# A change to a kernel

A Trainium2 kernel in raw Bass. Each change is traced through the code before it is run; then its result is given, and at the end why.

## The inputs

From the reference program:

~~~python
kernel_name = 'mk_recurrent_d1_jaxref_r2_e43003'
_drawn_inputs = setup_inputs
def setup_inputs(seed: int=0):
    np.random.seed(seed)
    _w = jnp.asarray
    def _L0_attn_setup():
        import jax, jax.numpy as jnp
        import numpy as np
        B, C, L = (64, 256, 2048)
        key = jax.random.key(seed)
        x = jax.random.normal(key, (B, C, L), dtype=jnp.float32)
        return {'x': x}
    _L0_attn_in = _L0_attn_setup()
    def _L0_ffn_setup():
        import jax, jax.numpy as jnp
        import numpy as np
        def sparsemax(z):
            E = z.shape[-1]
            z_sorted = -jnp.sort(-z, axis=-1)
            z_cum = jnp.cumsum(z_sorted, axis=-1)
            k = jnp.arange(1, E + 1, dtype=z.dtype)
            support = 1.0 + k * z_sorted > z_cum
            k_z = jnp.sum(support, axis=-1, keepdims=True)
            tau_sum = jnp.take_along_axis(z_cum, k_z.astype(jnp.int32) - 1, axis=-1)
            tau = (tau_sum - 1.0) / k_z.astype(z.dtype)
            return jnp.maximum(z - tau, 0.0)
        key = jax.random.key(seed)
        ks = jax.random.split(key, 6)
        B, S, D_IN, D_OUT, E, R = (8, 1024, 2048, 2048, 8, 16)
        x = jax.random.normal(ks[0], (B, S, D_IN), dtype=jnp.float32)
        W_base = jax.random.normal(ks[1], (D_OUT, D_IN), dtype=jnp.float32) * D_IN ** (-0.5)
        b_base = jax.random.normal(ks[2], (D_OUT,), dtype=jnp.float32) * 0.01
        W_router = jax.random.normal(ks[3], (E, D_IN), dtype=jnp.float32) * D_IN ** (-0.5)
        b_router = jnp.zeros((E,), dtype=jnp.float32)
        lora_A = jax.random.normal(ks[4], (E, D_IN, R), dtype=jnp.float32) * D_IN ** (-0.5)
        lora_B = jnp.zeros((E, R, D_OUT), dtype=jnp.float32)
        return {'x': x, 'W_base': W_base, 'b_base': b_base, 'W_router': W_router, 'b_router': b_router, 'lora_A': lora_A, 'lora_B': lora_B}
    _L0_ffn_in = _L0_ffn_setup()
    _d = {'L0_attn_x': _L0_attn_in['x'], 'L0_ffn_W_base': _L0_ffn_in['W_base'], 'L0_ffn_b_base': _L0_ffn_in['b_base'], 'L0_ffn_W_router': _L0_ffn_in['W_router'], 'L0_ffn_b_router': _L0_ffn_in['b_router'], 'L0_ffn_lora_A': _L0_ffn_in['lora_A'], 'L0_ffn_lora_B': _L0_ffn_in['lora_B']}
    _x0 = _d['L0_attn_x']
    _d['L0_attn_x'] = jax.random.normal(jax.random.fold_in(jax.random.key(seed), 1), (2, 2048, 2048), dtype=_x0.dtype)
    del _x0
    return _d
def setup_inputs(seed=0):
    import zlib
    import numpy as np
    out = dict(_drawn_inputs(seed))
    spreads = {'L0_ffn_b_router': (0.0, 0.658), 'L0_ffn_lora_B': (0.0, 0.1)}
    factors = {'L0_ffn_b_base': 8.0}
    for name, (base, spread) in spreads.items():
        noise = np.random.default_rng([zlib.crc32(name.encode()), seed]).standard_normal(out[name].shape)
        drawn = base * np.exp(spread * noise) if base else spread * noise
        out[name] = jnp.asarray(drawn.astype(out[name].dtype))
    for name, factor in factors.items():
        out[name] = (out[name] * factor).astype(out[name].dtype)
    return out
~~~

## The kernel

This version passes the check below. Parts that the changes do not touch are left out, as marked.

~~~python
def build(nc, x, W, b_base, Wr, b_router, lora_A, lora_B, out, g_dram):
    from contextlib import ExitStack
    import concourse.bass as bass
    from concourse import mybir
    F32, F16, BF16, U32 = mybir.dt.float32, mybir.dt.float16, mybir.dt.bfloat16, mybir.dt.uint32
    ALU = mybir.AluOpType
    ACT = mybir.ActivationFunctionType
    AX = mybir.AxisListType
    ds = bass.ds
    P = 128
    _, C, L = x.shape
    O = W.shape[0]
    E, _, R = lora_A.shape
    ER = E * R
    KB = L // P
    CH = 512
    NQ = L // CH
    BPQ = CH // P
    HALF = KB // 2
    PAIRS = C // P
    AUG = ER + E
    XS = 2.0 ** 8
    EPS = 1e-5
    AHEAD = 1
    EXP = 1 << 23
    B_PAIRS = 8
    B_STATS = PAIRS // B_PAIRS
    D_STEPS = B_PAIRS
    D_PAIRS = (PAIRS - B_PAIRS) // D_STEPS
    B_TILES = 2 * B_PAIRS
    WT = O // P
    IT_A, IT_R, IT_AT, IT_W = 0, 1, 2, 3
    ITEMS = IT_W + WT
    G_X0 = 0
    G_A = G_X0 + 4
    G_X1 = G_A + 4
    G_AT = G_X1 + 4
    G_W = G_AT + 4
    G_X2 = G_W + 4 * WT
    TB = G_X2 - 4 * 2
    HB = TB - 4
    PX = 8
    xr = x.rearrange("b c l -> (b c) l")
    outr = out.rearrange("b c l -> (b c) l")
    with ExitStack() as ctx:
        def sb(name, shape, dt):
            return ctx.enter_context(nc.sbuf_tensor(name, shape, dt))
        def sem(name):
            return ctx.enter_context(nc.semaphore(name))
# ... lines 50 to 60 left out
        xc = sb("xc", [P, 2, CH], F32)
# ... lines 62 to 67 left out
        pair_tab = sb("pair_tab", [P, 2, 2, 2], F32)
        bn = sb("bn", [P, 2, NQ, 6], F32)
        mv = sb("mv", [P, 2, 2], F32)
        vare = sb("vare", [P, 2], F32)
# ... lines 72 to 102 left out
        xo = [work[:, (2 + k) * CH:(3 + k) * CH] for k in range(2)]
        na = [work[:, (4 + k) * CH:(5 + k) * CH] for k in range(2)]
        gx = [work[:, (6 + k) * CH:(7 + k) * CH] for k in range(2)]
        ones = sb("ones", [P, P], F32)
        zb = [ctx.enter_context(nc.psum_tensor(f"zb{k}", [P, CH], F32)) for k in range(4)]
        tp = [ctx.enter_context(nc.psum_tensor(f"tp{k}", [P, CH], F32)) for k in range(2)]
        hb = ctx.enter_context(nc.psum_tensor("hb", [P, CH], F32))
        hwb = ctx.enter_context(nc.psum_tensor("hwb", [P, CH], F32))
        dsum = hwb[:, P:P + 2 * KB]
        s_const = sem("s_const")
        s_bias = sem("s_bias")
        s_ident = sem("s_ident")
        s_x0 = sem("s_x0")
        s_item = [sem(f"s_item{k}") for k in range(4)]
        s_ag = sem("s_ag")
        s_l1 = sem("s_l1")
        s_scaled = sem("s_scaled")
        s_at = sem("s_at")
        s_diag = sem("s_diag")
        s_zused = sem("s_zused")
        s_rt = sem("s_rt")
        s_rhi = sem("s_rhi")
        s_row = sem("s_row")
        s_rowu = sem("s_rowu")
        s_var = sem("s_var")
        s_std = sem("s_std")
        s_rstd = sem("s_rstd")
        s_xc = [sem(f"s_xc{k}") for k in range(2)]
        s_xn = sem("s_xn")
        s_tp = sem("s_tp")
        s_hi = sem("s_hi")
        s_lo = sem("s_lo")
        s_h = sem("s_h")
        s_hw = sem("s_hw")
        s_hwtp = sem("s_hwtp")
        s_hwT = sem("s_hwT")
        s_z = sem("s_z")
        s_zb = sem("s_zb")
        s_g = sem("s_g")
        s_gst = [sem(f"s_gst{k}") for k in range(2)]
        s_xp = sem("s_xp")
        s_xnp = sem("s_xnp")
        s_acc0 = sem("s_acc0")
        s_acc = sem("s_acc")
        s_dsum = sem("s_dsum")
        s_d = sem("s_d")
        s_e = sem("s_e")
        s_fin = sem("s_fin")
        s_fl = [sem(f"s_fl{k}") for k in range(2)]
        s_nrm = sem("s_nrm")
        s_out = [sem(f"s_out{k}") for k in range(2)]
        TILES_D = 2 * D_PAIRS
        early = [("early", n, q) for n in range(2) for q in range(NQ)]
        units, per_tile = [], {}
        for t in range(TILES_D):
            share = [early.pop(0) for _ in range(2 * NQ // TILES_D)]
            per_tile[t] = []
            for group in (share[0:2], share[2:3], [("tile", t, 0)], [("tile", t, 1)], share[3:] + [("tile", t, 2)],
                          [("tile", t, 3)]):
                per_tile[t].append(range(len(units), len(units) + len(group)))
                units += group
        assert not early and len(units) == TILES_D * NQ + 2 * NQ
        UNITS = len(units)
        load_count, total = [], [0, 0]
        for k, u in enumerate(units):
            total[k % 2] += 48 if u[0] == "early" else 32
            load_count.append(total[k % 2])
        fin0 = 2
        def tile_of(i, t):
            return B_TILES + TILES_D * i + t, B_PAIRS + D_PAIRS * i + t // 2, t % 2
        def next_of(j, n):
            return (j, 1) if n == 0 else (j + 1, 0)
        def rows(n, j):
            return ds(j * P + n * C, P)
        def cols(q):
            return slice(q * CH, (q + 1) * CH)
        def unit_place(i, u):
            kind, t, q = u
            if kind == "early":
                return t, i, q, None
            T, j, n = tile_of(i, t)
            return n, j, q, T
        block = ctx.enter_context(nc.Block())
        @block.sync
        def _(sp):
            for n in range(2):
                sp.dma_start(raw0[n], xr[rows(n, 0), :]).then_inc(s_x0, 16)
            sp.dma_start(stage[IT_A].rearrange("p (e v) -> p e v", e=E),
                         lora_A.rearrange("e (p k) r -> p e (k r)", p=P)).then_inc(s_item[IT_A], 16)
            sp.dma_start(stage[IT_R][0:E, :], Wr).then_inc(s_item[IT_R], 16)
            def load_chunk(T, j, n, q, group=None):
                if group is not None:
                    sp.wait_ge(s_tp, group + 1)
                sp.dma_start(xc[:, q % 2, :], xr[rows(n, j), cols(q)]).then_inc(s_xc[q % 2], 16)
            def load_w(m):
                k = (IT_W + m) % 4
                sp.dma_start(stage[k], W[m * P:(m + 1) * P, :]).then_inc(s_item[k], 16)
            load_w(0)
            sp.wait_ge(s_ag, 1)
            load_w(1)
            sp.wait_ge(s_rt, 1)
            load_w(2)
            sp.dma_start(b_lora[:, :], lora_B.rearrange("e r o -> (e r) o")).then_inc(s_const, 16)
            sp.dma_start(bias_r[:, :], b_router.rearrange("(a e) -> a e", a=1).to_broadcast([P, E]))\
                .then_inc(s_const, 16)
            for m in range(3, WT):
                sp.wait_ge(s_tp, G_AT + 4 * (m - 2))
                load_w(m)
                if m == 4:
                    sp.dma_start(bias[:, :], b_base.rearrange("(a o) -> a o", a=1).to_broadcast([P, O]))\
                        .then_inc(s_bias, 16)
                    for q in range(2):
                        load_chunk(2, 1, 0, q)
            def load_pair(p, order):
                sp.wait_ge(s_acc, AHEAD + order)
                for n in range(2):
                    sp.dma_start(xp[n], xr[rows(n, p), :]).then_inc(s_xp, 16)
            for n in range(2):
                sp.wait_ge(s_tp, G_X2 - 4 * (2 - n))
                sp.dma_start(xp[n], xr[rows(n, 1), :]).then_inc(s_xp, 16)
            load_chunk(2, 1, 0, 2, G_X2)
            load_chunk(2, 1, 0, 3, G_X2 + 1)
            def load_next(T, i, n, qs):
                nj, nn = next_of(i, n)
                for q in qs:
                    load_chunk(T + 1, nj, nn, q, TB + 4 * (T + 1) + q - 2)
            def early_pair(i, first=False):
                for n in range(2):
                    T = 2 * i + n
                    if first and n == 0:
                        load_next(T, i, n, (0, 1))
                        load_pair(0, 1)
                        load_next(T, i, n, (2, 3))
                        load_pair(2, 2)
                    else:
                        load_pair(B_STATS * i + n, B_STATS * i + n)
                        load_next(T, i, n, range(NQ))
            early_pair(1, first=True)
            with sp.Fori(2, B_PAIRS) as i:
                early_pair(i)
            for k in range(2):
                sp.wait_ge(s_gst[k], AHEAD + 16 * B_TILES * 2)
            def load_unit(i, k, ahead=0):
                n, j, q, _ = unit_place(i, units[k])
                b = k % 2
                down = ahead * P
                sp.dma_start(xa[b], xr[down:, :][rows(n, j), cols(q)]).then_inc(s_fl[b], 16)
                sp.dma_start(xo[b], xr[down:, :][rows(1 - n, j), cols(q)]).then_inc(s_fl[b], 16)
                if units[k][0] == "early":
                    sp.dma_start(gx[b], g_dram[down:, :][ds(j * P + n * B_PAIRS * P, P), cols(q)])\
                        .then_inc(s_fl[b], 16)
            def store_unit(i, k, last):
                n, j, q, _ = unit_place(i, units[k])
                sp.wait_ge(s_fin, fin0 + UNITS * i + k + 1)
                sp.dma_start(outr[rows(n, j), cols(q)], na[k % 2]).then_inc(s_out[k % 2], 16)
                if k + 2 < UNITS:
                    load_unit(i, k + 2)
                elif not last:
                    load_unit(i, k + 2 - UNITS, 1)
            sp.wait_ge(s_fin, fin0)
            load_unit(0, 0)
            load_unit(0, 1)
            def final_step(i, last=False):
                for t in range(TILES_D):
                    T, j, n = tile_of(i, t)
                    nj, nn = next_of(j, n)
                    e0, e1, f0, f1, f2, f3 = per_tile[t]
                    def load_next(q):
                        if last and t == TILES_D - 1:
                            return
                        sp.wait_ge(s_tp, TB + PX + 4 * (T + 1) + q - 1)
                        sp.dma_start(xc[:, q % 2, :], xr[rows(nn, nj), cols(q)]).then_inc(s_xc[q % 2], 16)
                    load_next(2)
                    for k in e0:
                        store_unit(i, k, last)
                    load_next(3)
                    for k in e1:
                        store_unit(i, k, last)
                    for group in (f0, f1, f2, f3):
                        for k in group:
                            store_unit(i, k, last)
            with sp.Fori(0, D_STEPS - 1) as i:
                final_step(i)
            final_step(D_STEPS - 1, last=True)
            for k in range(2):
                sp.wait_ge(s_out[k], AHEAD + 16 * D_STEPS * UNITS // 2)
        @block.gpsimd
        def _(pool):
            nc.gpsimd.memset(ident[:, :], 0.0).then_inc(s_ident, 1)
            nc.gpsimd.memset(ones[:, :], 1.0).then_inc(s_ident, 1)
            nc.gpsimd.memset(one8[:, :], 1.0).then_inc(s_ident, 1)
            for e in range(E):
                nc.gpsimd.memset(kio[:, e:e + 1], float(e + 1)).then_inc(s_ident, 1)
            for s in (s_hw, s_hwT, s_hwtp, s_z, s_acc, *s_gst, *s_out):
                nc.gpsimd.nop().then_inc(s, AHEAD)
            for tab in (mean, rs):
# ... lines 299 to 302 left out
            for n in range(2):
                pool.wait_ge(s_tp, G_X2 - 4 * n)
                nc.gpsimd.memset(acc[n], 0.0).then_inc(s_acc0, 1)
        IDENT = 6 + E
        def item_dst(w, a, m, q):
            if m >= IT_W:
                return w[:, 4 * q:4 * q + 4, (m - IT_W) * P:(m - IT_W + 1) * P]
            return a[:, 4 * q:4 * q + 4, 0:ER]
        def item_group(m):
            return G_AT if m == IT_AT else G_W + 4 * (m - IT_W)
        def x_group(T):
            return (G_X0, G_X1, G_X2)[T]
        @block.scalar
        def _(act):
            def row_sums(m, halves=(0, 1)):
                np_ = E if m == IT_R else P
                if 0 in halves:
                    if m == IT_AT:
                        act.wait_ge(s_at, 1)
                    else:
                        act.wait_ge(s_item[m % 4], 16 * (m // 4 + (m % 4 != IT_AT)))
                for h in halves:
                    part = slice(h * HALF, (h + 1) * HALF)
                    if m == IT_AT:
                        spare = a_lo[:, part, 0:ER]
                    else:
                        at = (m - IT_W if m >= IT_W else WT - 1) * P
                        spare = w_lo[0:np_, part, at:at + P]
                    nc.scalar.activation(spare, stage[m % 4][0:np_, :].rearrange("p (k c) -> p k c", k=KB)[:, part, :],
                                         ACT.Abs, accum_out=l1[0:np_, h, m:m + 1]).then_inc(s_l1, 1)
            def root():
                nc.scalar.activation(std[:, :], vare[:, :], ACT.Sqrt).then_inc(s_std, 1)
            def evacuate(dst, bank, group):
                act.wait_ge(s_tp, group + 1)
                nc.scalar.activation(dst, tp[bank][:, :].rearrange("p (k r) -> p k r", k=4), ACT.Copy)\
                    .then_inc(s_hi, 1)
            def item_hi(m):
                for q in range(4):
                    evacuate(item_dst(w_hi, a_hi, m, q), q % 2, item_group(m) + q)
                    if q % 2 == 1 and m + 2 < ITEMS:
                        row_sums(m + 2, (q // 2,))
            def hi_part(n, q, group):
                evacuate(xt_hi[:, n, 4 * q:4 * q + 4, :], q % 2, group)
            def hwT_out(T, n):
                act.wait_ge(s_hwtp, AHEAD + T + 1)
                nc.scalar.activation(hwT[:, n, :], hwb[0:ER, 0:P], ACT.Copy).then_inc(s_hwT, 1)
            def silu(count, b):
                act.wait_ge(s_zb, count + 1)
                nc.scalar.activation(zs[:, b, :], zs[:, b, :], ACT.Silu).then_inc(s_g, 1)
            def store_g(count, b, n, j, q):
                act.wait_ge(s_g, count + 1)
                act.dma_start(g_dram[ds(j * P + n * B_PAIRS * P, P), cols(q)], zs[:, b, :]).then_inc(s_gst[b], 16)
            act.wait_ge(s_var, 1)
            root()
            row_sums(IT_R)
            act.wait_ge(s_rt, 1)
            nc.scalar.activation(a_hi[:, :, ER:AUG], hb[:, 0:P].rearrange("p (k e) -> p k e", e=E), ACT.Copy)\
                .then_inc(s_rhi, 1)
            for q in range(4):
                hi_part(0, q, G_X0 + q)
            row_sums(IT_W)
            for q in range(4):
                hi_part(1, q, G_X1 + q)
            row_sums(IT_AT)
            item_hi(IT_AT)
            for m in range(IT_W, ITEMS):
                item_hi(m)
                c, place = divmod(m - IT_W - 4, 4)
                if c == 0 and place < 2:
                    hwT_out(place, place)
                if c >= 1 and place < 2:
                    silu(2 * (c - 1) + place, place)
                    store_g(2 * (c - 1) + place, place, place, 0, c - 1)
            def pair_root(p):
                act.wait_ge(s_var, p + 1)
                root()
            def pair_norm(order, scale=r2, offset=std):
                for n in range(2):
                    nc.scalar.activation(xp[n], xp[n], ACT.Identity, scale=scale[:, n:n + 1],
                                         bias=offset[:, n:n + 1]).then_inc(s_xnp, 1)
            pair_root(1)
            for n in range(2):
                silu(4 + n, n)
                store_g(4 + n, n, n, 0, 2)
            act.wait_ge(s_rstd, 2)
            pair_norm(0)
            act.wait_ge(s_z, AHEAD + 7)
            for q in range(4):
                hi_part(0, q, G_X2 + q)
            for n in range(2):
                silu(6 + n, n)
                store_g(6 + n, n, n, 0, 3)
            def early_tile(i, n, first=False, last=False):
                T = 2 * i + n
                p = B_STATS * i + n
                def hi(q):
                    hi_part(1 - n, q, TB + 4 * (T + 1) + q)
                def norm_stats():
                    pair_root(p)
                    act.wait_ge(s_rstd, p + 1)
                    pair_norm(p)
                if first:
                    act.wait_ge(s_z, AHEAD + 4 * T)
                    hi(0)
                    act.wait_ge(s_xp, 64)
                    pair_norm(1, rstd[:, :, 0], nmr[:, :, 0])
                else:
                    norm_stats()
                    act.wait_ge(s_z, AHEAD + 4 * T)
                    hi(0)
                hi(1)
                hwT_out(T, n)
                if last:
                    act.wait_ge(s_d, 1)
                    nc.scalar.activation(ex[:, :], ex[:, :], ACT.Exp).then_inc(s_e, 1)
                hi(2)
                if last:
                    load_ahead(i + 1, n, 0)
                silu(4 * T, 0)
                silu(4 * T + 1, 1)
                store_g(4 * T, 0, n, i, 0)
                store_g(4 * T + 1, 1, n, i, 1)
                hi(3)
                if last:
                    load_ahead(i + 1, n, 1)
                silu(4 * T + 2, 0)
                store_g(4 * T + 2, 0, n, i, 2)
                if first:
                    norm_stats()
                silu(4 * T + 3, 1)
                store_g(4 * T + 3, 1, n, i, 3)
            def load_ahead(j, n, q):
                act.dma_start(xc[:, q, :], xr[rows(n, j), cols(q)]).then_inc(s_xc[q], 16)
            early_tile(1, 0, first=True)
            early_tile(1, 1)
            with act.Fori(2, B_PAIRS - 1) as i:
                for n in range(2):
                    early_tile(i, n)
            early_tile(B_PAIRS - 1, 0)
            early_tile(B_PAIRS - 1, 1, last=True)
            def norm_unit(i, k):
                n, j, q, _ = unit_place(i, units[k])
                b = k % 2
                act.wait_ge(s_fl[b], total[b] * i + load_count[k])
                act.wait_ge(s_out[b], AHEAD + 16 * (UNITS // 2 * i + k // 2))
                f = pair_tab[:, 0 if units[k][0] == "early" else 1]
                nc.scalar.activation(na[b], xa[b], ACT.Identity, scale=f[:, 0, n:n + 1], bias=f[:, 1, n:n + 1])
                nc.scalar.activation(xo[b], xo[b], ACT.Identity, scale=f[:, 0, 1 - n:2 - n],
                                     bias=f[:, 1, 1 - n:2 - n]).then_inc(s_nrm, 1)
            def pair_columns(slot, j):
                act.drain()
                nc.scalar.copy(pair_tab[:, slot, 0, :], rstd[:, :, ds(j, 1)].rearrange("p n a -> p (n a)"))
                nc.scalar.copy(pair_tab[:, slot, 1, :], nmr[:, :, ds(j, 1)].rearrange("p n a -> p (n a)"))
                act.drain()
            def final_step(i, last=False):
                pair_columns(0, i)
                for t in range(TILES_D):
                    T, j, n = tile_of(i, t)
                    if n == 0:
                        pair_columns(1, j)
                    e0, e1, f0, f1, f2, f3 = per_tile[t]
                    def norms(group):
                        for k in group:
                            norm_unit(i, k)
                    def hi(q):
                        if last and t == TILES_D - 1:
                            return
                        hi_part(1 - n, q, TB + PX + 4 * (T + 1) + q)
                        if q >= 2 and not (last and t >= TILES_D - 2):
                            load_ahead(j + 1, n, q - 2)
                    norms(e0)
                    act.wait_ge(s_z, AHEAD + 4 * T)
                    hi(0)
                    norms(e1)
                    hi(1)
                    hwT_out(T, n)
                    norms(f0)
                    silu(4 * T, 0)
                    silu(4 * T + 1, 1)
                    hi(2)
                    norms(f1)
                    hi(3)
                    silu(4 * T + 2, 0)
                    norms(f2)
                    silu(4 * T + 3, 1)
                    norms(f3)
            with act.Fori(0, D_STEPS - 1) as i:
                final_step(i)
            final_step(D_STEPS - 1, last=True)
        @block.vector
        def _(dve):
            v = nc.vector
            def row_stats(src):
                for n in range(2):
                    for q in range(NQ):
                        v.bn_stats(bn[:, n, q, :], src[n][:, cols(q)])
                dve.drain()
                for n in range(2):
                    v.bn_aggr(mv[:, n, :], bn[:, n, :, :])
                dve.drain()
                v.tensor_scalar(vare[:, :], mv[:, :, 1], EPS, None, ALU.add).then_inc(s_var, 1)
            def row_tables(j, count):
                dve.wait_ge(s_std, count)
                v.reciprocal(r2[:, :], std[:, :])
                dve.drain()
                v.scalar_tensor_tensor(out=std[:, :], in0=mv[:, :, 0], scalar=-1.0, in1=r2[:, :],
                                       op0=ALU.mult, op1=ALU.mult)
                v.tensor_copy(mean[:, :, ds(j, 1)].rearrange("p n a -> p (n a)"), mv[:, :, 0])
                v.tensor_scalar(rs[:, :, ds(j, 1)].rearrange("p n a -> p (n a)"), r2[:, :], XS, None, ALU.mult)
                v.tensor_copy(rstd[:, :, ds(j, 1)].rearrange("p n a -> p (n a)"), r2[:, :])
                dve.drain()
                v.tensor_copy(nmr[:, :, ds(j, 1)].rearrange("p n a -> p (n a)"), std[:, :]).then_inc(s_rstd, 1)
            def scale_of(m):
                np_ = E if m == IT_R else P
                one = slice(m, m + 1)
                dve.wait_ge(s_l1, 2 * {IT_R: 1, IT_W: 2, IT_AT: 3}.get(m, m))
                v.tensor_scalar(l1[0:np_, 0, one], l1[0:np_, 0, one], l1[0:np_, 1, one], 2.0 ** -100, ALU.add, ALU.max)
                dve.drain()
                v.tensor_scalar(eb[0:np_, one], l1[0:np_, 0, one].bitcast(U32), 0xFF * EXP, None, ALU.bitwise_and)
                dve.drain()
                v.tensor_scalar(sc[0:np_, one], eb[0:np_, one], -1.0, float((2 * 127 + 14) * EXP), ALU.mult, ALU.add)
                v.tensor_scalar(us[0:np_, one], eb[0:np_, one], float(-(14 + 8) * EXP), None, ALU.add)
                dve.drain()
                v.tensor_scalar(isc[0:np_, one], sc[0:np_, one].bitcast(F32), XS, None, ALU.mult)
            def scale_half(m, h):
                np_ = E if m == IT_R else P
                half = stage[m % 4][0:np_, h * L // 2:(h + 1) * L // 2]
                v.tensor_scalar(half, half, sc[0:np_, m:m + 1].bitcast(F32), None, ALU.mult).then_inc(s_scaled, 1)
            def scale_item(m):
                scale_of(m)
                scale_half(m, 0)
                scale_half(m, 1)
            def norm_raw(n, q):
                v.tensor_scalar(xc[:, q % 2, :], raw0[n][:, cols(q)], mean[:, n, 0:1], rs[:, n, 0:1],
                                ALU.subtract, ALU.mult).then_inc(s_xn, 1)
            def norm_chunk(T, j, n, q):
                dve.wait_ge(s_xc[q % 2], 16 * (2 * (T - 2) + q // 2 + 1))
                v.tensor_scalar(xc[:, q % 2, :], xc[:, q % 2, :], mean[:, n, ds(j, 1)], rs[:, n, ds(j, 1)],
                                ALU.subtract, ALU.mult).then_inc(s_xn, 1)
            def split(dst, hi, bank, count):
                dve.wait_ge(s_hi, count)
                v.tensor_tensor(dst, tp[bank][:, :].rearrange("p (k r) -> p k r", k=4), hi, ALU.subtract)\
                    .then_inc(s_lo, 1)
            def lo_part(n, q, count):
                split(xt_lo[:, n, 4 * q:4 * q + 4, :], xt_hi[:, n, 4 * q:4 * q + 4, :], q % 2, count)
            def item_lo(m, between):
                for q in range(4):
                    split(item_dst(w_lo, a_lo, m, q), item_dst(w_hi, a_hi, m, q), q % 2, item_group(m) + q + 1 - 4)
                    if q < 3 and m + 1 < ITEMS:
                        scale_of(m + 1) if q == 0 else scale_half(m + 1, q - 1)
                    for slot, work_, *args in between:
                        if slot == q:
                            work_(*args)
            def build_diag(slot, columns):
                for a, (col, np_) in enumerate(columns):
                    v.tensor_scalar(slot[0:np_, a * P:a * P + np_], ident[0:np_, 0:np_], col, None, ALU.mult)
                dve.drain()
                v.memset(sp_n[:, :], 0.0).then_inc(s_diag, 1)
            def build_rows(c):
                if c:
                    dve.wait_ge(s_row, 2 * c + 1)
                for k, table in enumerate((us[:, :].bitcast(F32), isc[:, :])):
                    build_diag(diag[k], [(table[:, IT_W + 4 * c + a:IT_W + 4 * c + a + 1], P) for a in range(4)])
            def read_rows(c):
                dve.wait_ge(s_row, 2 * c + 2)
                v.tensor_copy(unscale[:, cols(c)], hwb[:, :]).then_inc(s_rowu, 1)
                dve.wait_ge(s_row, 2 * c + 3)
                v.tensor_tensor(b_lora[:, cols(c)], b_lora[:, cols(c)], hb[:, :], ALU.mult).then_inc(s_rowu, 1)
# ... lines 571 to 608 left out
            def mix_h(T):
                dve.wait_ge(s_h, T + 1)
                dve.wait_ge(s_hwtp, AHEAD + T)
                v.tensor_tensor(haug[:, :], hb[:, 0:AUG], unscale_aug[:, :], ALU.mult)
                dve.drain()
                v.tensor_tensor(sp_z[:, :], haug[:, ER:AUG], bias_r[:, :], ALU.add)
                dve.drain()
                v.max(sp_s[:, :], sp_z[:, :])
                dve.drain()
                v.tensor_tensor_scan(sp_c[:, :], one8[:, :], sp_s[:, :], 0.0, ALU.mult, ALU.add)
                v.tensor_tensor(sp_k[:, :], sp_s[:, :], kio[:, :], ALU.mult)
                dve.drain()
                v.scalar_tensor_tensor(out=sp_u[:, :], in0=sp_k[:, :], scalar=1.0, in1=sp_c[:, :],
                                       op0=ALU.add, op1=ALU.is_gt, accum_out=sp_n[:, 0:1])
                dve.drain()
                v.scalar_tensor_tensor(out=sp_v[:, :], in0=sp_s[:, :], scalar=1.0, in1=sp_u[:, :],
                                       op0=ALU.mult, op1=ALU.mult, accum_out=sp_n[:, 1:2])
                v.reciprocal(sp_n[:, 2:3], sp_n[:, 0:1])
                dve.drain()
                v.tensor_scalar(sp_n[:, 3:4], sp_n[:, 1:2], -1.0, sp_n[:, 2:3], ALU.add, ALU.mult)
                dve.drain()
                v.tensor_scalar(sp_w[:, :], sp_z[:, :], sp_n[:, 3:4], 0.0, ALU.subtract, ALU.max)
                dve.drain()
                v.tensor_tensor(hw[:, :].rearrange("p (e r) -> p e r", e=E),
                                haug[:, 0:ER].rearrange("p (e r) -> p e r", e=E),
                                sp_w[:, :].rearrange("p (e a) -> p e a", a=1).to_broadcast([P, E, R]),
                                ALU.mult).then_inc(s_hw, 1)
            def z_out(chunks):
                for count, bank, q, b in chunks:
                    dve.wait_ge(s_z, AHEAD + count + 1)
                    v.tensor_tensor(zs[:, b, :], zb[bank][:, :], unscale[:, cols(q)], ALU.mult).then_inc(s_zused, 1)
                dve.drain()
                for count, bank, q, b in chunks:
                    v.tensor_tensor(zs[:, b, :], zs[:, b, :], bias[:, cols(q)], ALU.add).then_inc(s_zb, 1)
            def first_z_out(c, n):
                if c == 0 and n == 0:
                    dve.wait_ge(s_bias, 16)
                if c:
                    dve.wait_ge(s_gst[n], AHEAD + 16 * c)
                z_out([(2 * c + n, 2 * (c % 2) + n, c, n)])
            def g_stored(T, q):
                dve.wait_ge(s_gst[q % 2], AHEAD + 16 * (2 * T + q // 2))
            dve.wait_ge(s_const, 32)
            for m in range(IT_W, ITEMS):
                c, place = divmod(m - IT_W - 4, 4)
                between = []
                if c == 0 and place < 2:
                    between.append((1, mix_h, place))
                if c >= 1 and place < 2:
                    between.append((1, first_z_out, c - 1, place))
                if place == 2:
                    between.append((3, build_rows, c + 1))
                if place == 3:
                    between.append((3, read_rows, c + 1))
                item_lo(m, between)
            def pair_stats(p, order):
                dve.wait_ge(s_xp, 32 * order + 32)
                row_stats(xp)
                row_tables(p, p + 1)
            def pair_sums(order, half):
                part = slice(half * 1024, half * 1024 + 1024)
                if half == 0:
                    dve.wait_ge(s_xnp, 2 * order + 2)
                v.tensor_tensor(dtmp, xp[1][:, part], xp[0][:, part], ALU.subtract)
                dve.drain()
                v.tensor_tensor(xp[0][:, part], xp[0][:, part], dtmp, ALU.mult)
                v.tensor_tensor(xp[1][:, part], xp[1][:, part], dtmp, ALU.mult)
                dve.drain()
                v.tensor_tensor(acc[0][:, part], acc[0][:, part], xp[0][:, part], ALU.add)
                last = v.tensor_tensor(acc[1][:, part], acc[1][:, part], xp[1][:, part], ALU.subtract)
                if half == 1:
                    dve.drain()
                    v.memset(sp_v[:, :], 0.0).then_inc(s_acc, 1)
            pair_stats(1, 0)
            dve.drain()
            norm_chunk(2, 1, 0, 0)
            norm_chunk(2, 1, 0, 1)
            first_z_out(2, 0)
            first_z_out(2, 1)
            dve.wait_ge(s_acc0, 2)
            pair_sums(0, 0)
            lo_part(0, 0, HB + 4 * 2 + 1)
            norm_chunk(2, 1, 0, 2)
            lo_part(0, 1, HB + 4 * 2 + 2)
            norm_chunk(2, 1, 0, 3)
            pair_sums(0, 1)
            lo_part(0, 2, HB + 4 * 2 + 3)
            lo_part(0, 3, HB + 4 * 2 + 4)
            first_z_out(3, 0)
            first_z_out(3, 1)
            def exponents():
                dve.wait_ge(s_dsum, 1)
                v.tensor_scalar(dcol[:, :], dsum, float(C) ** -0.5, None, ALU.mult)
                dve.drain()
                v.tensor_scalar(ex[:, 0:2 * KB], dcol[:, :], 0.0, -1.0, ALU.max, ALU.mult)
                dve.drain()
                v.tensor_tensor(ex[:, 2 * KB:4 * KB], dcol[:, :], ex[:, 0:2 * KB], ALU.add).then_inc(s_d, 1)
            def p_columns():
                dve.wait_ge(s_e, 1)
                v.tensor_tensor(dcol[:, :], ex[:, 0:2 * KB], ex[:, 2 * KB:4 * KB], ALU.add)
                dve.drain()
                v.reciprocal(dcol[:, :], dcol[:, :])
                dve.drain()
                v.tensor_tensor(dcol[:, :], dcol[:, :], ex[:, 2 * KB:4 * KB], ALU.mult)
                dve.drain()
            def p_row(g):
                dve.wait_ge(s_tp, TB + 4 * (B_TILES + 1) + g + 1)
                v.tensor_copy(prow[g // NQ][:, cols(g % NQ)], tp[g % 2][:, :]).then_inc(s_lo, 1)
            def p_rows():
                for g in range(2 * NQ):
                    if g >= 2:
                        p_row(g - 2)
                    for a in range(BPQ):
                        v.tensor_scalar(diag[g % 2][:, a * P:(a + 1) * P], ident[:, :],
                                        dcol[:, BPQ * g + a:BPQ * g + a + 1], None, ALU.mult)
                    dve.drain()
                    v.memset(sp_n[:, :], 0.0).then_inc(s_diag, 1)
                p_row(2 * NQ - 2)
                p_row(2 * NQ - 1)
                dve.drain()
                v.memset(sp_n[:, :], 0.0).then_inc(s_fin, fin0)
                dve.drain()
            def early_tile(i, n, first=False, last=False):
                T = 2 * i + n
                nj, nn = next_of(i, n)
                p = B_STATS * i + n
                order = 1 if first else p
                def lo(q):
                    lo_part(nn, q, HB + 4 * (T + 1) + q + 1)
                mix_h(T)
                norm_chunk(T + 1, nj, nn, 0)
                norm_chunk(T + 1, nj, nn, 1)
                if not first:
                    pair_stats(p, p)
                    dve.drain()
                    pair_sums(order, 0)
                lo(0)
                norm_chunk(T + 1, nj, nn, 2)
                if first:
                    pair_sums(order, 0)
                pair_sums(order, 1)
                lo(1)
                norm_chunk(T + 1, nj, nn, 3)
                if last:
                    exponents()
                lo(2)
                if last:
                    p_columns()
                g_stored(T, 0)
                g_stored(T, 1)
                z_out([(4 * T, 0, 0, 0), (4 * T + 1, 1, 1, 1)])
                lo(3)
                if last:
                    p_rows()
                    for q in range(2):
                        norm_chunk(T + 2, i + 1, n, q)
                g_stored(T, 2)
                z_out([(4 * T + 2, 2, 2, 0)])
                if first:
                    pair_stats(p, p)
                    dve.drain()
                    pair_sums(p, 0)
                    pair_sums(p, 1)
                g_stored(T, 3)
                z_out([(4 * T + 3, 3, 3, 1)])
            early_tile(1, 0, first=True)
            early_tile(1, 1)
            with dve.Fori(2, B_PAIRS - 1) as i:
                for n in range(2):
                    early_tile(i, n)
            early_tile(B_PAIRS - 1, 0)
            early_tile(B_PAIRS - 1, 1, last=True)
            def finish(i, k):
                kind, _t, _q = units[k]
                n, j, q, T = unit_place(i, units[k])
                b = k % 2
                dve.wait_ge(s_nrm, UNITS * i + k + 1)
                v.tensor_tensor(xo[b], xo[b], na[b], ALU.subtract)
                dve.drain()
                v.tensor_tensor(xo[b], xo[b], prow[n][:, cols(q)], ALU.mult)
                dve.drain()
                v.scalar_tensor_tensor(out=na[b], in0=na[b], scalar=2.0, in1=xo[b], op0=ALU.mult, op1=ALU.add)
                dve.drain()
                if kind == "tile":
                    dve.wait_ge(s_g, 4 * T + q + 1)
                v.tensor_tensor(na[b], na[b], gx[b] if kind == "early" else zs[:, q % 2, :], ALU.mult)
                dve.drain()
                v.tensor_tensor(na[b], na[b], xa[b], ALU.add).then_inc(s_fin, 1)
            def final_step(i, last=False):
                for t in range(TILES_D):
                    T, j, n = tile_of(i, t)
                    nj, nn = next_of(j, n)
                    e0, e1, f0, f1, f2, f3 = per_tile[t]
                    def finishes(group):
                        for k in group:
                            finish(i, k)
                    def next_lo(q):
                        if last and t == TILES_D - 1:
                            return
                        lo_part(nn, q, HB + 4 * (T + 1) + q + 1)
                        if q < 2:
                            norm_chunk(T + 1, nj, nn, q + 2)
                    def norm_ahead(q):
                        if not (last and t >= TILES_D - 2):
                            norm_chunk(T + 2, j + 1, n, q)
                    mix_h(T)
                    finishes(e0)
                    next_lo(0)
                    finishes(e1)
                    next_lo(1)
                    z_out([(4 * T, 0, 0, 0), (4 * T + 1, 1, 1, 1)])
                    finishes(f0)
                    next_lo(2)
                    finishes(f1)
                    next_lo(3)
                    z_out([(4 * T + 2, 2, 2, 0)])
                    norm_ahead(0)
                    finishes(f2)
                    norm_ahead(1)
                    z_out([(4 * T + 3, 3, 3, 1)])
                    finishes(f3)
            with dve.Fori(0, D_STEPS - 1) as i:
                final_step(i)
            final_step(D_STEPS - 1, last=True)
        @block.tensor
        def _(pe):
            mm = nc.tensor.matmul
            def transpose_group(bank, src, group):
                if not isinstance(group, int) or group >= 2:
                    pe.wait_ge(s_lo, group - 1)
                for a in range(4):
                    last = nc.tensor.transpose(tp[bank][:, a * P:(a + 1) * P], src[:, a * P:(a + 1) * P], ident[:, :])
                last.then_inc(s_tp, 1)
            def transpose_chunk(T, q, group):
                pe.wait_ge(s_xn, 4 * T + q + 1)
                transpose_group(q % 2, xc[:, q % 2, :], group)
            def passes(n, k):
                return ((xt_hi[:, n, k, :], 0), (xt_hi[:, n, k, :], 1), (xt_lo[:, n, k, :], 0))
            def hidden(n):
                for k in range(KB):
                    for a, (lhs, w) in enumerate(passes(n, k)):
                        last = mm(hb[:, 0:AUG], lhs, (a_hi, a_lo)[w][:, k, :], start=(k == 0 and a == 0),
                                  stop=(k == KB - 1 and a == 2))
                last.then_inc(s_h, 1)
            def base(bank, n, c, ks):
                for k in ks:
                    for a, (lhs, w) in enumerate(passes(n, k)):
                        mm(zb[bank][:, :], lhs, (w_hi, w_lo)[w][:, k, cols(c)], start=(k == 0 and a == 0), stop=False)
            def lora(bank, n, c):
                mm(zb[bank][:, :], hwT[:, n, :], b_lora[:, cols(c)], start=False, stop=True).then_inc(s_z, 1)
            def transpose_hw(T):
                pe.wait_ge(s_hw, AHEAD + T + 1)
                pe.wait_ge(s_hwT, AHEAD + T)
                nc.tensor.transpose(hwb[0:ER, 0:P], hw[:, :], ident[:, :]).then_inc(s_hwtp, 1)
            def item_group_pe(m, q):
                if q == 0:
                    pe.wait_ge(s_scaled, 4 if m == IT_AT else 2 * (m - IT_W + 3))
                transpose_group(q % 2, stage[m % 4][:, 4 * q * P:4 * (q + 1) * P], item_group(m) + q)
            def make_rows(c):
                for k, bank in enumerate((hwb, hb)):
                    pe.wait_ge(s_diag, 2 + 2 * c + k)
                    mm(bank[:, :], ones[:, :], diag[k], start=True, stop=True).then_inc(s_row, 1)
# ... lines 871 to 895 left out
            hidden(0)
            for c in range(NQ - 1):
                banks = [2 * (c % 2) + n for n in range(2)]
                if c == 2:
# ... lines 900 to 913 left out
                for n in range(2):
                    lora(banks[n], n, c)
            pe.wait_ge(s_rowu, 2 + 2 * NQ)
            pe.wait_ge(s_zused, 4)
            base(2, 0, 3, range(KB))
            lora(2, 0, 3)
            for q in range(4):
                transpose_chunk(2, q, G_X2 + q)
                base(3, 1, 3, range(4 * q, 4 * q + 4))
            lora(3, 1, 3)
            def tile(T, n, px, sums=False, last=False):
                def next_chunk(q):
                    if not last:
                        transpose_chunk(T + 1, q, TB + px + 4 * (T + 1) + q)
                def bank_free(c):
                    pe.wait_ge(s_zused, 4 * T + c - 3)
                pe.wait_ge(s_lo, TB + px + 4 * T + 4)
                pe.wait_ge(s_hw, AHEAD + T)
                hidden(n)
# ... lines 933 to 956 left out
                for k in range(KB):
                    base(3, n, 3, [k])
                    if sums and k % 2 == 1:
                        g = k // 2
                        pe.wait_ge(s_diag, 1 + 2 * NQ + g + 1)
                        pe.wait_ge(s_lo, TB + 4 * (B_TILES + 1) + g - 1)
                        mm(tp[g % 2][:, :], ones[:, :], diag[g % 2], start=True, stop=True).then_inc(s_tp, 1)
                lora(3, n, 3)
            with pe.Fori(1, B_PAIRS - 1) as i:
                for n in range(2):
                    tile(2 * i + n, n, 0)
            tile(B_TILES - 2, 0, 0)
            tile(B_TILES - 1, 1, 0, sums=True)
            with pe.Fori(0, D_STEPS - 1) as i:
                for t in range(TILES_D):
                    T, _j, n = tile_of(i, t)
                    tile(T, n, PX)
            for t in range(TILES_D):
                T, _j, n = tile_of(D_STEPS - 1, t)
                tile(T, n, PX, last=(t == TILES_D - 1))
def kernel(L0_attn_x, L0_ffn_W_base, L0_ffn_b_base, L0_ffn_W_router, L0_ffn_b_router, L0_ffn_lora_A, L0_ffn_lora_B):
    import numpy as np
    import concourse.bacc as bacc
    from concourse import mybir
    from concourse.bass_utils import run_bass_kernel_spmd
# ... lines 982 to 987 left out
    args = [nc.dram_tensor(k, a.shape, mybir.dt.from_np(a.dtype), kind="ExternalInput").ap() for k, a in ins.items()]
    shape = ins["in_x"].shape
    out = nc.dram_tensor("out_0", shape, mybir.dt.float32, kind="ExternalOutput").ap()
    g_dram = nc.dram_tensor("g_early", (shape[1], shape[2]), mybir.dt.float32, kind="Internal").ap()
# ... lines 992 to 995 left out
~~~

## The check

Each version is built for the chip and then run in the instruction-level simulator with its race detector on. The run must end, and the outputs must be finite and agree with the reference within bounds. A version can fail by a data race, a semaphore race, a deadlock, NaN or inf, wrong values, a read of memory that it has not written, or a refusal by the build. The simulator fills memory that was never written with NaN and refuses most reads of bytes that still belong to an earlier tile.

## Change 1, to the kernel above

~~~diff
--- before.py
+++ after.py
@@ -157,7 +157,7 @@
         for t in range(TILES_D):
             share = [early.pop(0) for _ in range(2 * NQ // TILES_D)]
             per_tile[t] = []
-            for group in (share[0:2], share[2:3], [("tile", t, 0)], [("tile", t, 1)], share[3:] + [("tile", t, 2)],
+            for group in (share[0:2], share[2:4], [("tile", t, 0)], [("tile", t, 1)], share[4:] + [("tile", t, 2)],
                           [("tile", t, 3)]):
                 per_tile[t].append(range(len(units), len(units) + len(group)))
                 units += group
@@ -222,22 +222,29 @@
                 sp.dma_start(xp[n], xr[rows(n, 1), :]).then_inc(s_xp, 16)
             load_chunk(2, 1, 0, 2, G_X2)
             load_chunk(2, 1, 0, 3, G_X2 + 1)
-            def load_next(T, i, n, qs):
+            def load_rest(T, i, n):
                 nj, nn = next_of(i, n)
-                for q in qs:
+                for q in (2, 3):
                     load_chunk(T + 1, nj, nn, q, TB + 4 * (T + 1) + q - 2)
+            def load_ahead(T, j, n):
+                for q in range(2):
+                    load_chunk(T + 2, j, n, q, TB + 4 * (T + 1) + q + 2)
+            for q in range(2):
+                load_chunk(3, 1, 1, q, G_X2 + q + 2)
             def early_pair(i, first=False):
                 for n in range(2):
                     T = 2 * i + n
                     if first and n == 0:
-                        load_next(T, i, n, (0, 1))
                         load_pair(0, 1)
-                        load_next(T, i, n, (2, 3))
+                        load_rest(T, i, n)
                         load_pair(2, 2)
                     else:
                         load_pair(B_STATS * i + n, B_STATS * i + n)
-                        load_next(T, i, n, range(NQ))
+                        load_rest(T, i, n)
+                    load_ahead(T, i + 1, n)
             early_pair(1, first=True)
+            with sp.Fori(2, B_PAIRS) as i:
+                early_pair(i)
             with sp.Fori(2, B_PAIRS) as i:
                 early_pair(i)
             for k in range(2):
@@ -381,11 +388,11 @@
                     nc.scalar.activation(xp[n], xp[n], ACT.Identity, scale=scale[:, n:n + 1],
                                          bias=offset[:, n:n + 1]).then_inc(s_xnp, 1)
             pair_root(1)
+            act.wait_ge(s_rstd, 2)
+            pair_norm(0)
             for n in range(2):
                 silu(4 + n, n)
                 store_g(4 + n, n, n, 0, 2)
-            act.wait_ge(s_rstd, 2)
-            pair_norm(0)
             act.wait_ge(s_z, AHEAD + 7)
             for q in range(4):
                 hi_part(0, q, G_X2 + q)
@@ -416,19 +423,15 @@
                     act.wait_ge(s_d, 1)
                     nc.scalar.activation(ex[:, :], ex[:, :], ACT.Exp).then_inc(s_e, 1)
                 hi(2)
-                if last:
-                    load_ahead(i + 1, n, 0)
                 silu(4 * T, 0)
                 silu(4 * T + 1, 1)
                 store_g(4 * T, 0, n, i, 0)
                 store_g(4 * T + 1, 1, n, i, 1)
                 hi(3)
-                if last:
-                    load_ahead(i + 1, n, 1)
+                if first:
+                    norm_stats()
                 silu(4 * T + 2, 0)
                 store_g(4 * T + 2, 0, n, i, 2)
-                if first:
-                    norm_stats()
                 silu(4 * T + 3, 1)
                 store_g(4 * T + 3, 1, n, i, 3)
             def load_ahead(j, n, q):
@@ -685,17 +688,19 @@
             norm_chunk(2, 1, 0, 1)
             first_z_out(2, 0)
             first_z_out(2, 1)
-            dve.wait_ge(s_acc0, 2)
-            pair_sums(0, 0)
             lo_part(0, 0, HB + 4 * 2 + 1)
             norm_chunk(2, 1, 0, 2)
             lo_part(0, 1, HB + 4 * 2 + 2)
             norm_chunk(2, 1, 0, 3)
-            pair_sums(0, 1)
             lo_part(0, 2, HB + 4 * 2 + 3)
             lo_part(0, 3, HB + 4 * 2 + 4)
             first_z_out(3, 0)
+            dve.wait_ge(s_acc0, 2)
+            pair_sums(0, 0)
+            norm_chunk(3, 1, 1, 0)
+            norm_chunk(3, 1, 1, 1)
             first_z_out(3, 1)
+            pair_sums(0, 1)
             def exponents():
                 dve.wait_ge(s_dsum, 1)
                 v.tensor_scalar(dcol[:, :], dsum, float(C) ** -0.5, None, ALU.mult)
@@ -736,8 +741,6 @@
                 def lo(q):
                     lo_part(nn, q, HB + 4 * (T + 1) + q + 1)
                 mix_h(T)
-                norm_chunk(T + 1, nj, nn, 0)
-                norm_chunk(T + 1, nj, nn, 1)
                 if not first:
                     pair_stats(p, p)
                     dve.drain()
@@ -760,13 +763,14 @@
                 lo(3)
                 if last:
                     p_rows()
-                    for q in range(2):
-                        norm_chunk(T + 2, i + 1, n, q)
-                g_stored(T, 2)
-                z_out([(4 * T + 2, 2, 2, 0)])
                 if first:
                     pair_stats(p, p)
                     dve.drain()
+                norm_chunk(T + 2, i + 1, n, 0)
+                g_stored(T, 2)
+                z_out([(4 * T + 2, 2, 2, 0)])
+                norm_chunk(T + 2, i + 1, n, 1)
+                if first:
                     pair_sums(p, 0)
                     pair_sums(p, 1)
                 g_stored(T, 3)
~~~

### Trace

1. The diff, hunk by hunk.
 - Units: `share[2:3]` becomes `share[2:4]` and `share[3:]` becomes `share[4:]`, which regroups e1 and f2.
 - sync: `load_next` is split into `load_rest` (q 2, 3) and `load_ahead` (tile T+2, q 0, 1). Prologue loads for tile 3 are added. The loop `with sp.Fori(2, B_PAIRS)` now stands twice. Touched: xc, xp, s_xc, s_xp, s_tp, s_acc.
 - scalar: `pair_norm(0)` moves before silu/store_g 4+n. The `last` load_ahead calls go, and the `first` norm_stats moves up.
 - vector prologue: pair_sums(0, ·) moves later and norm_chunk(3, 1, 1, 0/1) is added.
 - vector early_tile: norm_chunk(T+1, q 0, 1) is removed and norm_chunk(T+2, ·, 0/1) is added near the end. Part of the `first` block moves.

2. Constants: PAIRS = 2048/128 = 16, B_PAIRS = 8, B_STATS = 2, D_STEPS = 8, D_PAIRS = 1, B_TILES = 16, TILES_D = 2, NQ = 4.

3. Do the new groups drop or repeat a unit? Each tile has a share of 4 earlies. The groups hold 2, 2, 1, 1, 0+1 and 1 units, or 8 per tile and 16 in all. The assert wants 2*4 + 8 = 16. sync, scalar and vector all walk `per_tile`, and load_count is rebuilt from the same list, so the counts agree.

4. Does the tile 3 prologue line up? `load_chunk(3, 1, 1, q, G_X2 + q + 2)` waits for s_tp ≥ G_X2+q+3, which is the transpose of tile 2's chunk q+2, the previous holder of `xc[:, q]`. The vector wait for T=3, q=0 is 16*(2*1+0+1) = 48. s_xc[0] has received tile 2 q0, tile 2 q2 and tile 3 q0, which is 48. This matches.

5. Can the prologue deadlock? Scalar now waits for s_rstd ≥ 2 before silu(4). Vector signals that in `pair_stats(1, 0)`, ahead of first_z_out(2, ·). Vector's lo_part(0, 0) needs scalar's hi_part(0, 0), which needs s_z ≥ AHEAD+7 from lora(2, 0, 3). That matmul waits only for s_rowu and s_zused ≥ 4 among printed waits. pair_sums(0, 0) waits for s_xnp ≥ 2, already produced. norm_chunk(3, ·) needs s_tp up to G_X2+4, whose groups wait for s_lo from the lo_parts now placed before it. No cycle.

6. Does the first early tile (T=2) hold? sync waits for s_acc ≥ 2 for load_pair(0, 1), which pair_sums(0, 1) provides. load_rest then loads tile 3 q2 after group TB+12, the transpose of tile 3 q0, already normalised in the prologue. load_pair(2, 2) waits for s_acc ≥ 3, from pair_sums(1, ·). load_ahead(2, 2, 0) waits for TB+12+q+3. Vector's pair_stats(2, 2) waits for s_xp ≥ 96 and s_std. Scalar's norm_stats follows hi(3), and hi(3) needs the tile 3 transposes, whose chunks are normalised before it. g_stored(2, 2) wants s_gst[0] ≥ 1+16*5, and the fifth store on that slot, store_g(8, 0), precedes hi(3). It proceeds.

7. A middle trip, i=4, T=8, in the first sync loop: load_pair(8) waits for s_acc ≥ 9, load_rest loads tile 9 q2, q3, and load_ahead loads tile 10 q0, q1 after the transposes of tile 9 q2, q3. Vector normalises tile 9 q2, q3, then tile 10 q0, q1. s_xn stays in chunk order for `pe.wait_ge(s_xn, 4 * T + q + 1)`.

8. The last trip, i=7: T=14 loads tile 16 q0, q1 and T=15 loads tile 17 q0, q1 (j=8, n=1). Vector's early_tile(7, 1) normalises T+2=17 with j=8. The scalar loads removed with `if last` are thereby replaced, so up to here s_xc is exact: after tile 17 q0, s_xc[0] has 2*15+1 = 31 increments, 496, which is the vector's wait for T=17 q=0.

9. What does the second `with sp.Fori(2, B_PAIRS)` do? It issues early_pair(2) to early_pair(7) again. No clear of s_acc or s_tp is printed on sync, so their counts are cumulative. Sync has just passed s_tp ≥ TB+4*16+1+2+1 = TB+68. The first repeated wait, `sp.wait_ge(s_acc, AHEAD + order)` with order 4, wants 5, while sync passed 16 for load_pair(15). It is already met.

10. Is the first repeated xp write a race? s_tp TB+68 needs s_lo ≥ TB+66, and vector's lo(1) for tile 16 follows pair_sums(15, ·). The printed pair 15 readers are therefore finished, so load_pair(4) alone may be ordered.

11. Next is load_rest(4, 2, 0): its waits want TB+20+1 and TB+20+2, far below TB+68, so both pass. It issues `sp.dma_start(xc[:, q % 2, :], ...)` for q=2 into xc[:, 0], which load_ahead(15, 8, 1) has just been told to fill with tile 17 q0. Between the two sync waits for nothing tied to that DMA's completion or to vector's norm_chunk(17, ·, 0). The Trainium skill's page DMA: Bandwidth & Descriptors states that two DMAs through one queue are not ordered in their writes and that only the completion semaphore orders them. Two writes to the same bytes are unordered.

12. The following repeats add more. load_pair(5) rewrites xp[0] and xp[1] behind load_pair(4) with a stale s_acc wait of 6. Further xc loads cross vector's in-place norm_chunk and PE's transpose reads.

13. Semaphores as well: vector's wait s_xc[0] ≥ 496 comes after p_rows, and the surplus +16s of the second loop can meet it instead of tile 17's load. That is a semaphore race, but its waiter comes later than the overlapping DMA writes. Later, `final_step` would also take pair 2 to 7 rows for tile 17 onward, which would be wrong values. No hang arises, since surplus increments only loosen `wait_ge`.

14. Left-out lines (parts of tile, the xp and work declarations) do not bear on the two back-to-back xc writes. The forecast is a data race on xc between the last load_ahead and the first load_rest of the repeated loop, certain because every repeated wait is stale. The s_xc semaphore race is the close second.

Verdict before the run: it fails with a data race (chance of passing: 2 in 100).

### Result

The version failed with a data race.

~~~text
RaceCondition: Single-core race (core 0)
WRITE(xc) without proper synchronization with prior op WRITE(xc) that updates s_xc0 to 496, but this WRITE only waited on s_xc0 >= 480. Both are SDMA packets (numbered per (queue, engine) ring, over the whole run, in the order their producers registered them): prior is packets on HWDGE queue of SP (qSPDynamicHW) engines 0,1,2,3,4,5,6,7,8,9,10,11,12,13,14,15 (#115 on engine 0); current is packets on HWDGE queue of SP (qSPDynamicHW) engines 0,1,2,3,4,5,6,7,8,9,10,11,12,13,14,15 (#119 on engine 0): same ring (engine 0), but no packet from #115 up to (not including) #119 carries DMB or WB, and a b [cut]
Prior Instruction I-241 :  SP DMACopy out=[dt.float32@xc_set:[[1024, 128], [1, 512]], R64[SP_bcreg0_lo:SP_bcreg0_hi]] in=[dt.float32@in_x_set:R[SP_tmp_239][[2048, 128], [1, 512]], R64[SP_bcreg0_lo:SP_bcreg0_hi]] queue=qSPDynamicHW mode=Copy oob_is_err=True cce_op=AluOpType.bypass single_packet=False ant_dge_precooked=True  update:S[s_xc0]+=16
Current Instruction I-291 :  SP DMACopy out=[dt.float32@xc_set:[[1024, 128], [1, 512]], R64[SP_bcreg0_lo:SP_bcreg0_hi]] in=[dt.float32@in_x_set:R[SP_tmp_289][[2048, 128], [1, 512]], R64[SP_bcreg0_lo:SP_bcreg0_hi]] queue=qSPDynamicHW mode=Copy oob_is_err=True cce_op=AluOpType.bypass single_packet=False ant_dge_precooked=True  update:S[s_xc0]+=16
~~~

## Trying a fix

Step 11 found this fault: prior I-241, the update of `s_xc0` to 496, is tile 17's q0 load; current I-291, ordered only after 480, is the repeated `load_rest`'s q2 load. The repair must remove the second `with sp.Fori(2, B_PAIRS) as i:` and its body.

~~~diff
--- before.py
+++ after.py
@@ -246,6 +246,4 @@
             with sp.Fori(2, B_PAIRS) as i:
                 early_pair(i)
-            with sp.Fori(2, B_PAIRS) as i:
-                early_pair(i)
             for k in range(2):
                 sp.wait_ge(s_gst[k], AHEAD + 16 * B_TILES * 2)
~~~

With one loop, tile 17's q0 load is the 31st on `s_xc[0]`, exactly 496, and the next writer of `xc[:, 0]` is `load_next(2)` in `final_step`, held until tile 17's q0 is transposed. Each xc and xp load again belongs to one tile or pair. The remaining risk is a fault hidden in the moved norms or the regrouped units; their counts and wait order came out consistent, so a pass is likely. Chance of passing: 92 in 100.

The patched version passed the check.

The run confirms that dropping the repeated loop clears the race; it does not test each moved line alone, and the patched version was not run on a chip. The patch cures the fault and gives up only the loop's repeat, whose loads no tile or pair was meant to read. The forecast's "the next writer of `xc[:, 0]`" is true of DMAs only: vector's `norm_chunk` for tile 17 q0 rewrites that slot in place first. The calls of `next_chunk` in `tile` are left out, so that `load_next(2)` waits for that chunk's transpose is read from the printed group numbers.

## Why change 1 failed

The deciding rule is the Trainium skill's, in DMA: Bandwidth & Descriptors: one queue does not order the writes of two DMAs, and only the completion semaphore does. Before the change the loop ran once, and each `load_chunk` in it waited on `s_tp` for the transpose of the slot's previous chunk, which follows vector's wait on `s_xc` for that chunk. A chip would be harmed: besides the unordered writes, surplus rows and `s_xc` increments would reach the tiles from 17 on (not run).

The trace in hindsight. The trace's forecast was right, by the right cause: step 11, resting on step 9. One false detail: step 13 says "pair 2 to 7 rows". The repeated loop's xc loads reach j = i + 1, so the row blocks run from 2 to 8. The patched version's pass supports steps 3 to 8, that the regrouping, the moved `pair_sums` and the replaced loads hold in the simulator. The semaphore race of step 13 and the xp rewrites of step 12 go with the deleted loop, so the patched version has neither. Step 14 set the left-out lines aside, and the reported pair of writes does not turn on them.

To carry over. When a change restructures a producer's loads, count its loop trips against the consumer's; a repeated loop finds its cumulative `wait_ge` thresholds already met, so its DMAs can run into buffers still being filled or read.
